# A change to a kernel

A Trainium2 kernel in raw Bass. Each change is traced through the code before it is run; then its result is given, and at the end why.

## The inputs

From the reference program:

~~~python
kernel_name = 'mk_recurrent_d1_jaxref_r8_ce7b84'
~~~

The reference program's inputs, by name, type and shape:

~~~text
L0_attn_x: float32 [8, 512, 128]
L0_attn_A: float32 [64, 64]
L0_attn_dt_A: float32 []
L0_attn_B_w: float32 [64, 128]
L0_attn_B_b: float32 [64]
L0_attn_C_w: float32 [64, 128]
L0_attn_C_b: float32 [64]
L0_attn_D_w: float32 [128, 64]
L0_attn_D_b: float32 [128]
L0_attn_conv_w: float32 [128, 1, 3]
L0_attn_conv_b: float32 [128]
L0_attn_gate_w: float32 [256, 128]
L0_attn_gate_b: float32 [256]
L0_attn_ln_in_g: float32 [128]
L0_attn_ln_in_b: float32 [128]
L0_attn_ln_st_g: float32 [64]
L0_attn_ln_st_b: float32 [64]
L0_ffn_ln_gamma: float32 [128]
L0_ffn_ln_beta: float32 [128]
L0_ffn_abel_w: float32 [128, 128]
L0_ffn_abel_b: float32 [128]
L0_ffn_moe_gate_w: float32 [128, 8]
L0_ffn_moe_gate_b: float32 [8]
L0_ffn_ew1: float32 [8, 128, 256]
L0_ffn_eb1: float32 [8, 256]
L0_ffn_ew2: float32 [8, 256, 128]
L0_ffn_eb2: float32 [8, 128]
L0_ffn_gens: float32 [3, 128, 128]
L0_ffn_gc_w: float32 [256, 1]
L0_ffn_gc_b: float32 [1]
~~~

## The kernel

This version passes the check below. Parts that the changes do not touch are left out, as marked.

~~~python
from contextlib import ExitStack
import concourse.bass as bass
from concourse import mybir
ALU = mybir.AluOpType
ACT = mybir.ActivationFunctionType
AX_X = mybir.AxisListType.X
F32 = mybir.dt.float32
BF16 = mybir.dt.bfloat16
I32 = mybir.dt.int32
P = 128
EPS = 1e-5
SCALE_STEPS = 5
TAYLOR = 10
UNROLL = 8
ROWS = 128
HALVES = 2
SEG = 16
ROUNDS = 5
RECORDS = 5
OUT_PLACES = 5
FIRST_STEP = 12
MAGIC_ROUNDS = 2
TOLERANCE = 1e-5
ROOT_TOLERANCE = 4e-4
NEWTON_ROUNDS = 2
ds = bass.ds
ROOT_SCALE = 0.375 ** 0.5
ROOT_MAGIC = float(0x5F3759DF - 3051435)
ROOT_LINEAR = -1.25 / ROOT_SCALE
ROOT_CONST = 1.875
MAGIC_LINEAR = -1.2512444 / ROOT_SCALE
MAGIC_CONST = 1.87624543
def build(nc, I, out):
    NB, T, H = I["L0_attn_x"].shape
    S = I["L0_attn_A"].shape[0]
    E, _, F = I["L0_ffn_ew1"].shape
    NROT = I["L0_ffn_gens"].shape[0]
    K = F // P
    SUB = T // P
    NS = NB * SUB
    L = T // SEG
    W = P + 1
    RECORD = F + K * W + K + (W + 1) // 2
    Q = NS // HALVES
    HALF_TILES = Q * P * 2 // ROWS + E - 1
    HALF_ROWS = HALF_TILES * ROWS
    TILES = HALVES * HALF_TILES
    RW = P + 1
    JUNK = HALF_ROWS + 1
    CHUNK = 3
# ... lines 51 to 53 left out
    with ExitStack() as ctx:
        sems = {}
        def sem(name):
            if name not in sems:
                sems[name] = ctx.enter_context(nc.semaphore(name))
            return sems[name]
        def sb(name, shape, dt=F32):
            return ctx.enter_context(nc.sbuf_tensor(name, shape, dt))
        banks = [ctx.enter_context(nc.psum_tensor(f"bank{i}", [P, 512], F32)) for i in range(8)]
# ... lines 63 to 67 left out
        earlier = sb("earlier", [P, P])
# ... lines 69 to 125 left out
        def fields(record):
            return (record[:, 0:F], [record[:, F + k * W:F + (k + 1) * W] for k in range(K)], record[:, F + K * W:F + K * W + K], record[:, F + K * W + K:].bitcast(BF16)[:, 0:W])
# ... lines 128 to 132 left out
        eb2_parts = nc.dram_tensor("eb2_parts", (E, 3, (W + 1) // 2), F32).ap()
# ... lines 134 to 140 left out
        X = sb("X", [P, NS, P])
# ... lines 142 to 149 left out
        CT = xaT[:, :, 0:2 * P].rearrange("p b (m n) -> p b m n", n=P)
# ... lines 151 to 162 left out
        XE, XT, EX, ET = (desk[:, i * 512:(i + 1) * 512].rearrange("p (m n) -> p m n", m=4) for i in range(4))
# ... lines 164 to 167 left out
        def buf(i):
            return fx[:, i * 512:(i + 1) * 512].rearrange("p (s h) -> p s h", s=SUB)
# ... lines 170 to 176 left out
        sorted_rows = [nc.dram_tensor(f"sorted_rows{h}", (HALF_ROWS, RW), F32).ap() for h in range(HALVES)]
        token_rows = [nc.dram_tensor(f"token_rows{h}", (JUNK + 2 * Q * P, W), F32).ap() for h in range(HALVES)]
        N_W = 21
# ... lines 180 to 205 left out
        def per_expert(ap):
            return ap.unsqueeze(2).broadcast_to([P, NS, E])
        def conv_tile(n):
            return xaT[:, n, :].rearrange("p (k n) -> p k n", k=SUB)
        def front_sync(sp):
            def load(dst, src, name="weights_loaded"):
                sp.dma_start(dst, src).then_inc(sem(name), 16)
            def as_col(name):
                return I[name].rearrange("(p a) -> p a", a=1)
# ... lines 215 to 259 left out
            def table(ins):
                tables[0] += 1
                ins.then_inc(sem("table"), 1)
                pool.wait_ge(sem("table"), tables[0])
            def ones_where(out, base, compare):
                table(pool.memset(out, 0.0))
                return pool.affine_select(out=out, in_=out, compare_op=compare, fill=1.0, base=base, pattern=[[-1, P]], channel_multiplier=1)
# ... lines 267 to 299 left out
            def bias_step(ins):
                bias_steps.append(ins)
                ins.then_inc(sem("bias_parts"), 1)
                pool.wait_ge(sem("bias_parts"), len(bias_steps))
            def own(i, shape):
                return ident[0:3, i:i + 1].unsqueeze(2).broadcast_to([3] + shape)
# ... lines 306 to 334 left out
        def front_tensor(pe):
            def z_transposes(n):
                pe.wait_ge(sem("z_ready"), n + 1)
                if n >= 2:
                    pe.wait_ge(sem("zT_used"), n - 1)
                for s in range(SUB):
                    t = pe.transpose(banks[7 * (n % 2)][:, s * P:(s + 1) * P], z_rows[:, n * SUB + s, :], ident[:, :])
                t.then_inc(sem("zT"), 1)
            def ew2_transposes(q):
                if q == 0:
                    pe.wait_ge(sem("ew2_loaded"), 16)
                for i in range(4):
                    t = pe.transpose(banks[3 + q][:, i * P:(i + 1) * P], ew2[:, 2 * q + i // K, i % K, :], ident[:, :])
                t.then_inc(sem("ew2_T"), 1)
            def gate_in(i):
                pe.wait_ge(sem("conv"), i + 1)
                if i < 2:
                    pe.wait_ge(sem("ew2T_copied"), i + 1)
                else:
                    pe.wait_ge(sem("gate_read"), i - 1)
                pe.matmul(banks[3 + i % 2][:, :], gate_wT[:, 1, :], xaT[:, conv_order[i], :], start=True, stop=True).then_inc(sem("gate_in"), 1)
            def tokens_product(bank, src, w, i, name):
                g = group_order[i]
                for k in range(8):
                    x = src[:, 2 * g + k // 4, (k % 4) * P:(k % 4 + 1) * P]
                    t = pe.matmul(banks[bank][:, k * S:(k + 1) * S], x, w, start=True, stop=True)
                t.then_inc(sem(name), 1)
            def B_product(i):
                pe.wait_ge(sem("gated"), min(2 * i + 3, NB))
                if i >= 2:
                    pe.wait_ge(sem("B_copied"), i - 1)
                elif i == 0:
                    pe.wait_ge(sem("ew2T_copied"), 3)
                    pe.wait_ge(sem("B_centred"), 1)
                tokens_product(5 * (1 - i % 2), gi, B_wT[:, :], i, "B_proj")
            def ew2_rotation(e):
                if e >= 2:
                    pe.wait_ge(sem("ew2r_ready"), e - 1)
                for k in range(K):
                    t = pe.matmul(banks[1 + e % 2][:, k * W:(k + 1) * W], ew2T[:, e, k, :], Rall[:, :], start=True, stop=True)
                t.then_inc(sem("ew2_rotated"), 1)
            def router(n):
                if n == 0:
                    pe.wait_ge(sem("small_loaded"), 32)
                    pe.wait_ge(sem("ew2T_copied"), 4)
                pe.wait_ge(sem("zT_used"), n + 1)
                for q in range(n * SUB, (n + 1) * SUB):
                    x = xT[:, n, (q % SUB) * P:(q % SUB + 1) * P]
                    t = pe.matmul(banks[6][:, q * E:(q + 1) * E], x, router_w[:, :], start=True, stop=True)
                t.then_inc(sem("router"), 1)
# ... lines 385 to 419 left out
            for k in range(SCALE_STEPS):
# ... lines 421 to 432 left out
                elif k == 3:
                    z_transposes(7)
                else:
                    gate_in(0)
                if k == 1:
# ... lines 438 to 485 left out
        def front_scalar(act):
# ... lines 487 to 490 left out
            def ew2_copy(q):
                act.wait_ge(sem("ew2_T"), q + 1)
                act.copy(ew2T[:, 2 * q:2 * q + 2, :, :], banks[3 + q][:, :].rearrange("p (e k f) -> p e k f", e=2, k=K)).then_inc(sem("ew2T_copied"), 1)
            def affine(n):
                act.wait_ge(sem("zT"), n + 1)
                z = banks[7 * (n % 2)][:, :]
                act.activation(xpad[:, n * SUB + 1:(n + 1) * SUB + 1, :], z.rearrange("p (k n) -> p k n", k=SUB), ACT.Identity,
                               bias=col["ln_in_b"], scale=col["ln_in_g"]).then_inc(sem("affine"), 1)
                act.activation(xT[:, n, :], z, ACT.Identity, bias=col["ln_beta"], scale=col["ln_gamma"]).then_inc(sem("zT_used"), 1)
            def conv_centre(i):
                n = conv_order[i]
                act.wait_ge(sem("affine"), n + 1)
                act.activation(conv_tile(n), xpad[:, n * SUB + 1:(n + 1) * SUB + 1, :], ACT.Identity, bias=col["conv_b"], scale=conv_w1)\
                   .then_inc(sem("conv_centre"), 1)
            def gate(i):
                act.wait_ge(sem("gate_in"), i + 1)
                act.activation(gi[:, conv_order[i], :], banks[3 + i % 2][:, :], ACT.Tanh, scale=0.5, bias=half_gate_b).then_inc(sem("gate_read"), 1)
            def rotated_copy(e):
                act.wait_ge(sem("ew2_rotated"), e + 1)
                act.copy(experts[:, e, F:F + K * W], banks[1 + e % 2][:, 0:K * W]).then_inc(sem("ew2r_ready"), 1)
# ... lines 511 to 534 left out
            for k in range(SCALE_STEPS + 1):
                if k == 0:
                    act.wait_ge(sem("exp_T"), 1)
                else:
                    act.wait_ge(sem("square_T"), k)
                act.copy(ET[:, :, :], banks[2][:, :].rearrange("p (m n) -> p m n", m=4)).then_inc(sem("squared_T"), 1)
# ... lines 541 to 577 left out
        def front_vector(dve):
            steps = {"norm_step": 0, "matrix_step": 0, "routing_step": 0}
            def step(ins, name):
                steps[name] += 1
                ins.then_inc(sem(name), 1)
                dve.wait_ge(sem(name), steps[name])
            def stats(n):
                if n % 2 == 0:
                    dve.wait_ge(sem("x_loaded"), 64)
                for s in range(SUB):
                    t = dve.bn_stats(st[:, n * SUB + s, :], X[:, n * SUB + s, :])
                t.then_inc(sem("stats"), 1)
            def z_tile(n):
                for s in range(SUB):
                    q = n * SUB + s
                    t = dve.tensor_scalar(z_rows[:, q, :], X[:, q, :], rz[:, q:q + 1], nmz[:, q:q + 1], ALU.mult, ALU.add)
                t.then_inc(sem("z_ready"), 1)
            def conv(*tiles):
                for i in tiles:
# ... lines 597 to 600 left out
                    elif n == 0:
                        dve.wait_ge(sem("edges"), 4)
                    else:
                        dve.wait_ge(sem("affine"), n + 2)
                    o = conv_tile(n)
# ... lines 606 to 613 left out
            def gated(i):
                n = conv_order[i]
                dve.wait_ge(sem("gate_read"), i + 1)
                dve.scalar_tensor_tensor(out=gi[:, n, :], in0=gi[:, n, :], scalar=1.0, in1=xaT[:, n, :], op0=ALU.add, op1=ALU.mult).then_inc(sem("gated"), 1)
            def B_copy(i):
                g = group_order[i]
                dve.wait_ge(sem("B_proj"), i + 1)
                dve.tensor_tensor(Dv[:, g * 8:g * 8 + 8, :], banks[5 * (1 - i % 2)][:, :].rearrange("p (k n) -> p k n", n=S),
                                  bias_all[:, 2, :].unsqueeze(1).broadcast_to([P, 8, S]), ALU.add).then_inc(sem("B_copied"), 1)
            def norm_statistics(part):
# ... lines 624 to 632 left out
                elif part == 1:
# ... lines 634 to 637 left out
                    dve.scalar_tensor_tensor(out=nm1, in0=mean, scalar=-1.0, in1=r1, op0=ALU.mult, op1=ALU.mult)
                else:
                    dve.wait_ge(sem("std_ready"), 2)
                    step(dve.reciprocal(rz, tmp), "norm_step")
# ... lines 642 to 661 left out
            for k in range(TAYLOR - 1, 0, -1):
# ... lines 663 to 667 left out
                elif k == 2:
                    z_tile(0)
                else:
                    z_tile(1)
                dve.wait_ge(sem("taylor_product"), TAYLOR - k)
# ... lines 673 to 678 left out
            for k in range(SCALE_STEPS):
# ... lines 680 to 683 left out
                elif k == 3:
                    z_tile(7)
                else:
                    conv(0)
                dve.wait_ge(sem("square_T"), k + 1)
# ... lines 689 to 717 left out
            def largest(logits, m, r, onehot, chosen):
                step(dve.tensor_reduce(m, logits, AX_X, ALU.max), "routing_step")
                step(dve.tensor_tensor(onehot, logits, per_expert(m), ALU.is_equal), "routing_step")
                step(dve.tensor_tensor(onehot, onehot, rank[:, :, :], ALU.mult), "routing_step")
                step(dve.tensor_reduce(r, onehot, AX_X, ALU.max), "routing_step")
                step(dve.tensor_tensor(chosen, rank[:, :, :], per_expert(r), ALU.is_equal), "routing_step")
# ... lines 724 to 788 left out
        def first_start(dve):
            dve.wait_ge(sem("drive_sum"), 1)
            dve.tensor_scalar(kept_old, banks[1][:, 0:S], 1.0 / (8 * P), None, ALU.mult).then_inc(sem("mean_drive"), 1)
            dve.wait_ge(sem("mean_drive"), 1)
            square(dve, q_now, kept_old).then_inc(sem("norm"), 1)
            dve.wait_ge(sem("norm"), 1)
            first_guess(dve, 1)
            cubic(dve, y_now, z_now, y_now, "root", 1, MAGIC_LINEAR, MAGIC_CONST)
            dve.wait_ge(sem("root"), 1)
            dve.tensor_scalar(start_now, kept_old, y_now, None, ALU.mult).then_inc(sem("state"), 1)
# ... lines 799 to 818 left out
        HALF = UNROLL // 2
        PER = L + 1
        PER0 = L - FIRST_STEP + 1
        BASE = PER0 + (ROUNDS - 1) * PER
        def turns(r):
            return PER0 + (r - 1) * PER if r else 0
        def roots_before(r):
            return PER0 + (r - 1) * L if r else 1
        psY, psS, psF = banks[0][:, 0:S], banks[0][:, S:3 * S], banks[0][0:1, 3 * S:3 * S + P]
        psN, psN2, psK = banks[0][:, S:2 * S], banks[0][:, 2 * S:3 * S], banks[0][:, 5 * S:6 * S]
        def state(r, k):
            return Wst[:, k, :] if r == ROUNDS - 1 else ring[:, k % UNROLL, :]
        def cubic(dve, out, z, y, name, count, linear=ROOT_LINEAR, const=ROOT_CONST):
            dve.scalar_tensor_tensor(out=w_now, in0=z, scalar=linear, in1=z, op0=ALU.add, op1=ALU.mult).then_inc(sem("root_w"), 1)
            dve.wait_ge(sem("root_w"), count)
            dve.scalar_tensor_tensor(out=out, in0=w_now, scalar=const, in1=y, op0=ALU.add, op1=ALU.mult).then_inc(sem(name), 1)
        def square(dve, q, prev):
            return dve.tensor_tensor_reduce(sqj[:, :], prev, prev, ROOT_SCALE / S, ROOT_SCALE * EPS, ALU.mult, ALU.add, q)
        def first_guess(dve, count):
            dve.tensor_scalar(y_now.bitcast(I32), q_now.bitcast(I32), -0.5, ROOT_MAGIC, ALU.mult, ALU.add).then_inc(sem("root_y"), 1)
            dve.wait_ge(sem("root_y"), count)
            dve.scalar_tensor_tensor(out=z_now, in0=y_now, scalar=y_now, in1=q_now, op0=ALU.mult, op1=ALU.mult).then_inc(sem("root_z"), 1)
            dve.wait_ge(sem("root_z"), count)
        def root(dve, r, k, prev):
            turn = roots_before(r) + k - (0 if r else FIRST_STEP)
            rho = Rho[:, k:k + 1]
            if r < MAGIC_ROUNDS:
# ... lines 846 to 848 left out
                cubic(dve, rho, z_now, y_now, "root", turn, MAGIC_LINEAR, MAGIC_CONST)
            else:
                z = z_all[:, k:k + 1]
                dve.tensor_tensor_reduce(sqj[:, :], prev, prev, guess_scale[:, k:k + 1], guess_eps[:, k:k + 1], ALU.mult, ALU.add, z)\
                   .then_inc(sem("norm"), 1)
                dve.wait_ge(sem("norm"), turn)
                if r < ROUNDS - NEWTON_ROUNDS:
                    cubic(dve, rho, z, rho, "root", turn)
                else:
                    dve.scalar_tensor_tensor(out=rho, in0=z, scalar=1.5, in1=rho, op0=ALU.add, op1=ALU.mult).then_inc(sem("root"), 1)
        def vector_step(dve, r, k, while_waiting):
            first = 0 if r else FIRST_STEP
            turn = turns(r) + k - first + 1
            prev = state(r, k - 1) if k > first else start_now
            dve.wait_ge(sem("state"), turn)
            dve.transpose(wT[:, :], prev).then_inc(sem("state_T"), 1)
            if k == first:
                while_waiting()
                if r == ROUNDS - 1:
                    dve.wait_ge(sem(f"scattered{HALVES - 1}"), 16 * 2 * Q)
                dve.wait_ge(sem("product"), turn)
# ... lines 870 to 877 left out
        def vector_boundary(dve, r):
# ... lines 879 to 883 left out
            dve.tensor_scalar(ends[:, :], last, Rho[:, L:L + 1], None, ALU.mult).then_inc(sem("state_T"), 1)
            if MAGIC_ROUNDS - 1 <= r < ROUNDS - 1:
                unit = ROOT_SCALE if r + 1 < ROUNDS - NEWTON_ROUNDS else -0.5
                dve.scalar_tensor_tensor(out=guess_scale[:, 1:], in0=Rho[:, 1:], scalar=unit / S, in1=Rho[:, 1:], op0=ALU.mult, op1=ALU.mult)
                dve.scalar_tensor_tensor(out=guess_eps[:, 1:], in0=Rho[:, 1:], scalar=unit * EPS, in1=Rho[:, 1:], op0=ALU.mult, op1=ALU.mult)\
                   .then_inc(sem("guess"), 1)
            dve.wait_ge(sem("product"), turn)
            if r < 2:
                dve.tensor_copy(kept_old if r == 0 else secant_y, psN2)
                if r == 1:
                    dve.tensor_copy(new_old, psN)
                dve.tensor_copy(start_now, psN).then_inc(sem("state"), 1)
            elif r < ROUNDS - 1:
                dve.wait_ge(sem("secant"), 7 * (r - 2) + 5)
                dve.tensor_tensor_reduce(sqk[:, :], secant_x, psN2, x_inverse, x_offset, ALU.mult, ALU.add, x_factor).then_inc(sem("secant"), 1)
# ... lines 899 to 903 left out
                dve.scalar_tensor_tensor(out=start_now, in0=secant_y, scalar=x_factor, in1=psN, op0=ALU.mult, op1=ALU.add).then_inc(sem("state"), 1)
            else:
                dve.tensor_tensor(gaps[:, 0:S], psN, start_now, ALU.subtract).then_inc(sem("gap"), 1)
            if MAGIC_ROUNDS - 1 <= r < ROUNDS - 1:
                dve.wait_ge(sem("guess"), r - MAGIC_ROUNDS + 2)
        def secant_part(dve, r, k):
# ... lines 910 to 932 left out
        def vector_check(dve):
            dve.tensor_scalar(gaps[:, S:S + L], z_all[:, 1:L + 1], -2.0 * TOLERANCE / ROOT_TOLERANCE, -TOLERANCE / ROOT_TOLERANCE, ALU.mult, ALU.add)\
               .then_inc(sem("gap"), 1)
            dve.memset(ends[:, :], 0.0).then_inc(sem("cleared"), 1)
            dve.wait_ge(sem("gap"), 2)
            dve.tensor_scalar(below[:, :], gaps[:, :], TOLERANCE, None, ALU.is_le).then_inc(sem("check"), 1)
            dve.wait_ge(sem("check"), 1)
            dve.scalar_tensor_tensor(out=gaps[:, :], in0=gaps[:, :], scalar=-TOLERANCE, in1=below[:, :], op0=ALU.is_ge, op1=ALU.mult).then_inc(sem("check"), 1)
            dve.wait_ge(sem("check"), 2)
            dve.tensor_reduce(close[:, 0:1], gaps[:, :], AX_X, ALU.min).then_inc(sem("close_col"), 1)
        def vector_verdict(dve):
            dve.wait_ge(sem("close_row"), 1)
            dve.tensor_reduce(close1[:, 0:1], psF, AX_X, ALU.min).then_inc(sem("check"), 1)
            dve.wait_ge(sem("check"), 3)
            dve.tensor_copy(agreed[:, :], close1[:, 0:1]).then_inc(sem("agreed"), 1)
        def tensor_step(pe, turn):
            pe.wait_ge(sem("state_T"), turn)
            pe.sem_inc(sem("tick"), 1)
            for c in range(2):
                for a in range(4):
                    q = slice(32 * a, 32 * a + 32)
                    t = pe.matmul(psY[q], wT[q, 32 * c:32 * c + 32], Mrep[q, c, :], start=(c == 0), stop=(c == 1))
            t.then_inc(sem("product"), 1)
        def tensor_boundary(pe, turn):
            pe.wait_ge(sem("state_T"), turn)
            pe.matmul(psN, shift[:, :], ends[:, :], start=True, stop=True)
            pe.matmul(psN2, shift2[:, :], ends[:, :], start=True, stop=True).then_inc(sem("product"), 1)
        def vector_round(dve, r):
            def step(turn, count, prev, u, d):
                dve.wait_ge(sem("state"), turn)
                dve.transpose(wT[:, :], prev).then_inc(sem("state_T"), 1)
                exact_root(count, prev, rs[:, u:u + 1])
                dve.wait_ge(sem("product"), turn)
                dve.scalar_tensor_tensor(out=ring[:, u, :], in0=psY, scalar=rs[:, u:u + 1], in1=d, op0=ALU.mult, op1=ALU.add)\
                   .then_inc(sem("state"), 1)
# ... lines 968 to 1014 left out
        def tensor_round(pe, r):
            with pe.Fori(0, L // UNROLL) as j:
                for u in range(UNROLL):
                    tensor_step(pe, BASE + r * PER + j * UNROLL + u + 1)
            tensor_boundary(pe, BASE + r * PER + PER)
        def pool_round(pool, r):
            with pool.Fori(0, L // UNROLL) as j:
                for h in range(2):
                    at = j * UNROLL + h * HALF
                    part = slice(h * HALF, (h + 1) * HALF)
                    pool.wait_ge(sem("state"), BASE + r * PER + j * UNROLL + (h + 1) * HALF + 1)
                    pool.tensor_copy(Wst[:, ds(at, HALF), :], ring[:, part, :]).then_inc(sem("stored"), 1)
                    pool.tensor_copy(Rho[:, ds(at, HALF)], rs[:, part]).then_inc(sem("stored"), 1)
        def fallback(eng, one_round, redo):
            eng.wait_ge(sem("agreed"), 1)
            settled = eng.value_load(agreed[0:1, 0:1], min_val=0, max_val=1)
            with eng.If(settled < 1):
                if one_round is not None:
                    with eng.Fori(0, SEG) as r:
                        one_round(eng, r)
                redo(eng)
            eng.end_ifs()
        bank_in, bank_pre, bank_side = banks[5], banks[6], banks[7]
        gates = gi.rearrange("p b (s h) -> p b s h", s=SUB)
        abel = xT.rearrange("p b (s h) -> p b s h", s=SUB)
        outb = abel
        neg_half = sb("neg_half", [P, P])
        diagonals = experts[:, :, :].rearrange("p e r -> p (e r)")[:, 0:NB // HALVES * SUB * 2 * P]\
            .rearrange("p (n s j h) -> p n s j h", n=NB // HALVES, s=SUB, j=2)
        STEPS = (L - FIRST_STEP) + (ROUNDS - 1) * L
        def round_of(t):
            r, k = divmod(t + FIRST_STEP, L)
            return r, k, t + 1 + r
        LAST = STEPS - L
        SLOTS = TILES + 3
        FIRST_SLOT = 20
        SLOT_AT = {}
# ... lines 1052 to 1055 left out
        LAST_SLOT = max(SLOT_AT)
        ABEL_AT = {0: 0, 4: 1, 8: 2, 12: 3, 16: 4, 25: 5, 43: 6, 61: 7}
        GATE_AT = {1: 0, 5: 1, 9: 2, 13: 3, 17: 4, 31: 5, 49: 6, 67: 7}
        ROWS_AT = {3: 0, 7: 1, 11: 2, 15: 3, 19: 4, 37: 5, 55: 6, 73: 7}
        C_AT = {79: 0, 85: 1, 91: 2, 97: 3, 103: 4, 109: 5, 115: 6, 121: 7}
        SCATTER_LEAD = 12
        SCATTERS_AT = {t: (2, 1, 2, 1, 2)[t % 5] for t in range(20)}
# ... lines 1063 to 1065 left out
        MIX_AT = [79, 86, 93, 100, 122, 127, 132, 137]
        VALUES_PER_STEP = 2
        SUMMED = NB // HALVES
        def hidden_bank(g):
            return banks[1 + g % 2][:, 0:F]
        def out_bank(g):
            return banks[3 + g % 2][:, 0:W]
        def record_of(g):
            return fields(record[:, g % RECORDS])
        def value_steps(n):
            return MIX_AT[n] + 5, MIX_AT[n] + 5 + (3 * SUB + VALUES_PER_STEP - 1) // VALUES_PER_STEP
        def factors_before(n):
            return 5 * min(n, SUMMED) + 4 * max(n - SUMMED, 0)
        def summed_bank(n):
            return banks[1 + n - SUMMED]
        def factors(n):
            at = gains[:, n % 2]
            return (at[:, 0:2, :].rearrange("p a s -> p (a s)").rearrange("p (s j) -> p s j", j=2), at[:, 2, :], at[:, 3, :],
                    at[:, 4:6, :].rearrange("p a s -> p (a s)").rearrange("p (s j) -> p s j", j=2), at[:, 6, :])
        def factor_part(dve, n, part):
# ... lines 1086 to 1093 left out
            elif part == 2:
                dve.wait_ge(sem("factor"), factors_before(n) + 2)
                dve.wait_ge(sem("abel_rows"), n + 1)
                dve.tensor_tensor(u, u, dot_h[:, mine], ALU.add).then_inc(sem("factor"), 1)
            elif n >= SUMMED:
                dve.wait_ge(sem("mix_tanh"), n + 1)
                dve.tensor_scalar(rest_g, th, 1.0, None, ALU.add).then_inc(sem("factor"), 1)
            else:
                dve.wait_ge(sem("mix_tanh"), n + 1)
                dve.scalar_tensor_tensor(out=a, in0=th.unsqueeze(2).broadcast_to([P, SUB, 2]), scalar=1.0, in1=weights[:, mine, :],
                                         op0=ALU.add, op1=ALU.mult).then_inc(sem("factor"), 1)
                dve.tensor_scalar(rest_g, th, -0.5, 0.5, ALU.mult, ALU.add).then_inc(sem("factor"), 1)
        def value_part(dve, n, i):
# ... lines 1107 to 1114 left out
            if part < 2:
                t = dve.scalar_tensor_tensor(out=v[:, s, :], in0=pulls[:, n % 4, s, part, 0:P], scalar=a[:, s, part:part + 1], in1=v[:, s, :],
                                             op0=ALU.mult, op1=ALU.add)
                if s == SUB - 1:
                    t.then_inc(sem("value_part"), 1)
            else:
                t = dve.scalar_tensor_tensor(out=v[:, s, :], in0=abel[:, n, s, :], scalar=rest_g[:, s:s + 1], in1=v[:, s, :],
                                             op0=ALU.mult, op1=ALU.add)
                if s == SUB - 1:
                    t.then_inc(sem("ffn"), 1)
        def base_part(dve, n):
            dve.wait_ge(sem("mix_rows"), n + 1)
            dve.tensor_tensor(values[n % 4], values[n % 4], abel[:, n], ALU.add).then_inc(sem("base"), 1)
        def summed_part(dve, n, s):
            _, _, _, _, twice_g = factors(n)
            v = values[n % 4]
            if s == 0:
                dve.wait_ge(sem("factor"), factors_before(n) + 4)
                dve.wait_ge(sem("base"), n - SUMMED + 1)
                dve.wait_ge(sem("summed"), n - SUMMED + 1)
            t = dve.scalar_tensor_tensor(out=v[:, s, :], in0=summed_bank(n)[:, s * P:(s + 1) * P], scalar=twice_g[:, s:s + 1], in1=v[:, s, :],
                                         op0=ALU.mult, op1=ALU.add)
            if s == SUB - 1:
                t.then_inc(sem("ffn"), 1)
        def silu_part(dve, n):
            dve.wait_ge(sem("silu"), n + 1)
            v = values[n % 4]
            dve.scalar_tensor_tensor(out=v, in0=silus[n % 2], scalar=1.0, in1=v, op0=ALU.add, op1=ALU.mult).then_inc(sem("activated"), 1)
        def gate_part(dve, n):
            if n >= SUMMED:
                dve.wait_ge(sem("silu"), n + 1)
                dve.scalar_tensor_tensor(out=gates[:, n], in0=gates[:, n], scalar=1.0, in1=silus[n % 2], op0=ALU.add, op1=ALU.mult).then_inc(sem("mixed"), 1)
                return
            dve.wait_ge(sem("activated"), n + 1)
            dve.scalar_tensor_tensor(out=gates[:, n], in0=gates[:, n], scalar=1.0, in1=values[n % 4], op0=ALU.add, op1=ALU.mult).then_inc(sem("mixed"), 1)
# ... lines 1150 to 1172 left out
        def scalar_mix(act, n, t):
# ... lines 1174 to 1176 left out
            def x_rows(first, end):
                for s in range(first, end):
                    q = n * SUB + s
                    i = act.activation(v[:, s, :], X[:, q, :], ACT.Identity, scale=r1[:, q:q + 1], bias=nm1[:, q:q + 1])
                if end == SUB:
                    i.then_inc(sem("mix_rows"), 1)
# ... lines 1183 to 1193 left out
                act.wait_ge(sem("mixed"), n - SUMMED + 1)
# ... lines 1195 to 1200 left out
            elif n >= SUMMED and at == 8:
                act.wait_ge(sem("ffn"), n + 1)
                if n - 2 >= SUMMED:
                    act.wait_ge(sem("mixed"), n - 1)
                else:
                    act.wait_ge(sem("activated"), n - 1)
                act.activation(silus[n % 2], v, ACT.Silu).then_inc(sem("silu"), 1)
            elif n < SUMMED and t == value_steps(n)[1]:
                act.wait_ge(sem("ffn"), n + 1)
                if n >= 2:
                    act.wait_ge(sem("activated"), n - 1)
                act.activation(silus[n % 2], v, ACT.Tanh, scale=0.5).then_inc(sem("silu"), 1)
        def state_rows(n):
            return Wst[:, n * SUB:(n + 1) * SUB, :]
        def normalise(eng, again, n):
            r = Rho[:, n * SUB + 1:(n + 1) * SUB + 1]
            eng.tensor_tensor(state_rows(n), state_rows(n), r.unsqueeze(2).broadcast_to([P, SUB, S]), ALU.mult).then_inc(sem("normalised"), 1)
        def normalise_rows(act, n):
            act.wait_ge(sem("root"), roots_before(ROUNDS - 1) + (n + 1) * SUB)
            for q in range(n * SUB, (n + 1) * SUB):
                t = act.activation(Wst[:, q, :], Wst[:, q, :], ACT.Identity, scale=Rho[:, q + 1:q + 2])
            t.then_inc(sem("normalised"), 1)
        def state_transposes(pe, again, n):
            pe.wait_ge(sem("normalised"), NB * again + n + 1)
            if again or n:
                pe.wait_ge(sem("state_affine"), NB * again + n)
            else:
                pe.wait_ge(sem("rows_T"), TILES)
            for i in range(2):
                q = 2 * n + i
                t = pe.transpose(bank_in[:, i * P:(i + 1) * P], Wst[:, 2 * q:2 * q + 2, :].rearrange("p k n -> p (k n)"), ident[:, :])
            t.then_inc(sem("cs_T"), 1)
        def state_affine(act, again, n):
            act.wait_ge(sem("cs_T"), NB * again + n + 1)
            act.activation(csT[:, 2 * n:2 * n + 2, :], bank_in[:, 0:2 * P].rearrange("p (k n) -> p k n", k=2), ACT.Identity,
                           scale=col["ln_st_g"], bias=col["ln_st_b"]).then_inc(sem("state_affine"), 1)
        def scaled_by_C(dve, again, n):
            dve.wait_ge(sem("state_affine"), NB * again + n + 1)
            cs = csT[:, 2 * n:2 * n + 2, :]
            dve.tensor_tensor(cs, cs, CT[:, n], ALU.mult).then_inc(sem("csT"), 1)
        def ssm_bank(n):
            return (bank_side, bank_pre)[n % 2]
        def ssm_product(pe, again, n):
            pe.wait_ge(sem("csT"), NB * again + n + 1)
            if again or n >= 2:
                pe.wait_ge(sem("gated_ssm"), NB * again + n - 1)
            else:
                pe.wait_ge(sem("CT_copied"), NB)
            o = ssm_bank(n)
            pe.matmul(o[:, :], ones3[:, :], D_b3, start=True, stop=False)
            for s in range(SUB):
                t = pe.matmul(o[:, s * P:(s + 1) * P], csT[:, 2 * n + s // 2, :], D_wT[:, s % 2, :], start=False, stop=(s == SUB - 1))
            t.then_inc(sem("ssm"), 1)
        def gated_ssm(dve, again, n):
            dve.wait_ge(sem("ssm"), NB * again + n + 1)
            if not again:
                dve.wait_ge(sem("mixed"), n + 1)
            dve.scalar_tensor_tensor(out=outb[:, n], in0=ssm_bank(n)[:, :].rearrange("p (s h) -> p s h", s=SUB), scalar=0.25 if n < SUMMED else 0.5,
                                     in1=gates[:, n], op0=ALU.mult, op1=ALU.mult).then_inc(sem("gated_ssm"), 1)
        def residual(pool, again, n):
            pool.wait_ge(sem("gated_ssm"), NB * again + n + 1)
            pool.tensor_tensor(outb[:, n], outb[:, n], X[:, n * SUB:(n + 1) * SUB, :], ALU.add).then_inc(sem("final_rows"), 1)
        def store(sp, again, n):
            sp.wait_ge(sem("final_rows"), NB * again + n + 1)
            sp.dma_start(out.rearrange("b (q k) h -> (b q) k h", k=L)[:, n * SUB:(n + 1) * SUB, :], outb[:, n]).then_inc(sem("out_stored"), 16)
        def vector_redo(dve):
            dve.wait_ge(sem("out_stored"), 16 * NB)
            for n in range(NB):
                normalise(dve, 1, n)
            for n in range(NB):
                scaled_by_C(dve, 1, n)
                gated_ssm(dve, 1, n)
        def tensor_redo(pe):
            for n in range(NB):
                state_transposes(pe, 1, n)
                if n:
                    ssm_product(pe, 1, n - 1)
            ssm_product(pe, 1, NB - 1)
        def scalar_redo(act):
            for n in range(NB):
                state_affine(act, 1, n)
        def pool_redo(pool):
            for n in range(NB):
                residual(pool, 1, n)
        def store_redo(sp):
            for n in range(NB):
                store(sp, 1, n)
            sp.wait_ge(sem("out_stored"), 16 * NB * 2)
        def summed_at(t):
            for n in range(SUMMED, NB):
                if 0 <= t - MIX_AT[n] < SUB:
                    return n, t - MIX_AT[n]
            return None
        def tail_at(t, first):
            n, off = divmod(t - LAST - first, SUB)
            return n if off == 0 and 0 <= n < NB else None
        with nc.Block() as block:
            @block.tensor
            def _(pe):
                def abel_pre(n):
                    if n:
                        pe.wait_ge(sem("abel_rows"), n)
                    pe.matmul(bank_pre[:, :], abel_in[:, :], xT[:, n, :], start=True, stop=True).then_inc(sem("abel_pre"), 1)
                def gate_pre(n):
                    if n:
                        pe.wait_ge(sem("abel_rows"), n)
                    pe.matmul(bank_side[:, :], ones3[:, :], gate_b3, start=True, stop=False)
                    for s in range(SUB):
                        t = pe.matmul(bank_side[:, s * P:(s + 1) * P], xaT[:, n, s * P:(s + 1) * P], gate_wT[:, 0, :], start=False, stop=(s == SUB - 1))
                    t.then_inc(sem("gate_pre"), 1)
                def abel_transposes(n):
                    pe.wait_ge(sem("abel"), n + 1)
                    pe.wait_ge(sem("gate"), n + 1)
                    for s in range(SUB):
                        o = bank_pre[:, s * W:(s + 1) * W] if s < SUB - 1 else bank_side[:, 0:W]
                        t = pe.matmul(o, abel_now[:, s, :], ident_gc[:, :], start=True, stop=True)
                    t.then_inc(sem("abel_T"), 1)
                def C_proj(n):
                    pe.wait_ge(sem("abel_rows"), NB)
                    if n:
                        pe.wait_ge(sem("CT_copied"), n)
                    pe.matmul(bank_side[:, :], C_wT[:, :, :].rearrange("p a n -> p (a n)"), xaT[:, n, :], start=True, stop=True).then_inc(sem("C_proj"), 1)
                def rows_transpose(g):
                    if g % CHUNK == 0:
                        c = g // CHUNK
                        pe.wait_ge(sem(f"rows_in{c % 3}"), 16 * (c // 3 + 1))
                    if g:
                        pe.wait_ge(sem("rows_T"), g)
                    pe.transpose(bank_in[:, 0:P], rows_in[:, g % (3 * CHUNK), 0:P], ident[:, :]).then_inc(sem("rows_seen"), 1)
                def layer1(g):
                    w, _, _, _ = record_of(g)
                    pe.wait_ge(sem(f"record{g % RECORDS}"), 16 * (g // RECORDS + 1))
                    pe.wait_ge(sem("rows_T"), g + 1)
                    for k in range(K):
                        t = pe.matmul(hidden_bank(g)[:, k * P:(k + 1) * P], w[:, k * P:(k + 1) * P], rows_T[:, g % 2, :], start=True, stop=True)
                    t.then_inc(sem("pre_hidden"), 1)
                def layer2(g):
                    _, w, _, bias = record_of(g)
                    pe.wait_ge(sem("hidden"), g + 1)
                    if g >= 2:
                        pe.wait_ge(sem("rows_copied_out"), g - 1)
                    o = out_bank(g)
                    for k in range(K):
                        pe.matmul(o, hidden[:, g % 2, k, :], w[k], start=(k == 0), stop=False)
                    pe.matmul(o, ones_all3[:, :], bias, start=False, stop=True).then_inc(sem("rows_done"), 1)
                def summed_rows(n, s):
                    if s == 0:
                        pe.wait_ge(sem(f"pulled{n % 4}"), 16 * (n // 4 + 1))
                    if (n, s) == (SUMMED, 0):
                        pe.wait_ge(sem("neg_half"), 1)
                        pe.wait_ge(sem("hidden"), TILES)
                        pe.wait_ge(sem("rows_copied_out"), TILES)
                    pe.wait_ge(sem("diagonal"), (n - SUMMED) * SUB + s + 1)
                    o = summed_bank(n)[:, s * P:(s + 1) * P]
                    pe.matmul(o, neg_half[:, :], abel[:, n, s, :], start=True, stop=False)
                    for j in range(2):
                        t = pe.matmul(o, diagonals[:, n - SUMMED, s, j, :], pulls[:, n % 4, s, j, 0:P], start=False, stop=(j == 1))
                    if s == SUB - 1:
                        t.then_inc(sem("summed"), 1)
                def keep_warm(times, bank):
                    for _ in range(times):
                        pe.matmul(banks[bank][:, :], ones_all3[:, :], bias_all3[:, 1].rearrange("p s h -> p (s h)"), start=True, stop=True)
                front_tensor(pe)
                pe.wait_ge(sem("eb2_copied"), 1)
                pe.wait_ge(sem("ew2r_ready"), E)
                pe.wait_ge(sem("bias3_ready"), 1)
                pe.wait_ge(sem("sort_tables"), 1)
                pe.wait_ge(sem("weights_loaded"), 16 * N_W)
                keep_warm(12, 2)
                for t in range(STEPS):
                    r, k, turn = round_of(t)
                    if r == ROUNDS - 2 and k == 0:
                        pe.wait_ge(sem("state_T"), turn)
                        pe.matmul(psK, shift[:, :], start_now, start=True, stop=True)
                    tensor_step(pe, turn)
                    if t < FIRST_SLOT and t not in ABEL_AT and t not in GATE_AT and t not in ROWS_AT:
                        keep_warm(2, 2)
                    elif t > LAST_SLOT and t not in C_AT and tail_at(t, 6) is None and tail_at(t, 9) is None and summed_at(t) is None:
                        if t >= MIX_AT[NB - 1]:
                            pe.wait_ge(sem("ffn"), SUMMED + 1)
                        keep_warm(4, 4 if MIX_AT[SUMMED] <= t < MIX_AT[NB - 1] else 1)
                    if t in SLOT_AT:
                        j = SLOT_AT[t]
                        if 2 <= j < TILES + 2:
                            layer1(j - 2)
                        if j < TILES:
                            rows_transpose(j)
                        if j >= 3:
                            layer2(j - 3)
                    if t in ABEL_AT:
                        abel_pre(ABEL_AT[t])
                    if t in GATE_AT:
                        gate_pre(GATE_AT[t])
                    if t in ROWS_AT:
                        abel_transposes(ROWS_AT[t])
                    if t in C_AT:
                        C_proj(C_AT[t])
                    if summed_at(t) is not None:
                        summed_rows(*summed_at(t))
                    n = tail_at(t, 6)
                    if n is not None:
                        state_transposes(pe, 0, n)
                    n = tail_at(t, 9)
                    if n is not None:
                        ssm_product(pe, 0, n)
                    if k == L - 1:
                        tensor_boundary(pe, turn + 1)
                state_transposes(pe, 0, NB - 1)
                ssm_product(pe, 0, NB - 2)
                pe.wait_ge(sem("close_col"), 1)
                pe.transpose(psF, close[:, 0:1], ident[:, :]).then_inc(sem("close_row"), 1)
                ssm_product(pe, 0, NB - 1)
                fallback(pe, tensor_round, tensor_redo)
            @block.scalar
            def _(act):
                def C_rows(n):
                    act.wait_ge(sem("C_proj"), n + 1)
                    for a in range(2):
                        half = slice(a * S, (a + 1) * S)
                        t = act.activation(CT[half, n, :, :], bank_side[half, :].rearrange("p (m a h) -> p m a h", m=2, a=2)[:, :, a, :],
                                           ACT.Identity, bias=C_b_col[half])
                    t.then_inc(sem("CT_copied"), 1)
                def abel_gelu(n):
                    act.wait_ge(sem("abel_pre"), n + 1)
                    if n:
                        act.wait_ge(sem("abel_T"), n)
                    act.activation(abel_now, bank_pre[:, :].rearrange("p (s h) -> p s h", s=SUB), ACT.Gelu, bias=abel_b_col).then_inc(sem("abel"), 1)
                def gate_tanh(n):
                    act.wait_ge(sem("gate_pre"), n + 1)
                    act.activation(gi[:, n, :], bank_side[:, :], ACT.Tanh, scale=0.5).then_inc(sem("gate"), 1)
                def abel_copies(n):
                    act.wait_ge(sem("abel_T"), n + 1)
                    three = bank_pre[:, 0:3 * W].rearrange("p (s w) -> p s w", w=W)
                    q = n * SUB
                    act.copy(abel[:, n, 0:3, :], three[:, :, 0:P])
                    act.copy(abel[:, n, 3, :], bank_side[:, 0:P])
                    act.activation(dot_h[:, q:q + 3], three[:, :, P], ACT.Identity, scale=0.5, bias=half_gc_b)
                    act.activation(dot_h[:, q + 3:q + 4], bank_side[:, P:W], ACT.Identity, scale=0.5, bias=half_gc_b).then_inc(sem("abel_rows"), 1)
                def rows_transposed(g):
                    act.wait_ge(sem("rows_seen"), g + 1)
                    if g >= 2:
                        act.wait_ge(sem("pre_hidden"), g - 1)
                    act.activation(rows_T[:, g % 2, :], bank_in[:, 0:P], ACT.Identity, scale=col["ln_gamma"], bias=col["ln_beta"]).then_inc(sem("rows_T"), 1)
                def gelus(g):
                    _, _, bias, _ = record_of(g)
                    act.wait_ge(sem("pre_hidden"), g + 1)
                    if g >= 2:
                        act.wait_ge(sem("rows_done"), g - 1)
                    for k in range(K):
                        t = act.activation(hidden[:, g % 2, k, :], hidden_bank(g)[:, k * P:(k + 1) * P], ACT.Gelu, bias=bias[:, k:k + 1])
                    t.then_inc(sem("hidden"), 1)
                def rows_copied(g):
                    act.wait_ge(sem("rows_done"), g + 1)
                    if g >= OUT_PLACES:
                        act.wait_ge(sem(f"rows_out{g % OUT_PLACES}"), 16 * (g // OUT_PLACES))
                    act.copy(rows_out[:, g % OUT_PLACES, :], out_bank(g)).then_inc(sem("rows_copied_out"), 1)
                front_scalar(act)
                act.wait_ge(sem("weights_ready"), 1)
                act.activation(neg_half[:, :], ident[:, :], ACT.Identity, scale=-0.5).then_inc(sem("neg_half"), 1)
                for t in range(STEPS + 12):
                    if t in SLOT_AT:
                        j = SLOT_AT[t]
                        if 2 <= j < TILES + 2:
                            gelus(j - 2)
                        if j < TILES:
                            rows_transposed(j)
                        if j >= 3:
                            rows_copied(j - 3)
                    if t in ABEL_AT:
                        abel_gelu(ABEL_AT[t])
                    if t in GATE_AT:
                        gate_tanh(GATE_AT[t])
                    if t in ROWS_AT:
                        abel_copies(ROWS_AT[t])
                    if t in C_AT:
                        C_rows(C_AT[t])
                    for n in range(NB):
                        scalar_mix(act, n, t)
                    n = tail_at(t, 5)
                    if n is not None and n < NB - 1:
                        normalise_rows(act, n)
                    n = tail_at(t, 6)
                    if n is not None:
                        state_affine(act, 0, n)
                fallback(act, None, scalar_redo)
            @block.vector
            def _(dve):
                def while_waiting(t):
                    for n in range(NB):
                        vector_mix(dve, n, t)
                    n = tail_at(t, 8)
                    if n is not None:
                        scaled_by_C(dve, 0, n)
                    n = tail_at(t, 11)
                    if n is not None:
                        gated_ssm(dve, 0, n)
                    n = tail_at(t, 12)
                    if n is not None:
                        residual(dve, 0, n)
                front_vector(dve)
                first_start(dve)
                for t in range(STEPS):
                    r, k, turn = round_of(t)
                    vector_step(dve, r, k, lambda: while_waiting(t))
                    secant_part(dve, r, k)
                    if k == L - 1:
                        vector_boundary(dve, r)
                normalise(dve, 0, NB - 1)
                scaled_by_C(dve, 0, NB - 2)
                vector_check(dve)
                scaled_by_C(dve, 0, NB - 1)
                for t in range(STEPS, STEPS + 12):
                    for n in range(NB):
                        vector_mix(dve, n, t)
                vector_verdict(dve)
                residual(dve, 0, NB - 3)
                gated_ssm(dve, 0, NB - 2)
                residual(dve, 0, NB - 2)
                gated_ssm(dve, 0, NB - 1)
                residual(dve, 0, NB - 1)
                fallback(dve, vector_round, vector_redo)
            @block.gpsimd
            def _(pool):
                def scatter(i):
                    h, i = divmod(i, 2 * Q)
                    q, j = h * Q + i // 2, i % 2
                    pool.indirect_dma_start(sorted_rows[h], bass.IndirectOffsetOnAxis(ap=slots[:, j, q:q + 1], axis=0), sort_rows[:, q, :], None)\
                        .then_inc(sem(f"scattered{h}"), 16)
                def row_numbers(c):
                    mine = slice(c * CHUNK, (c + 1) * CHUNK)
                    here = slice((c % 3) * CHUNK, (c % 3 + 1) * CHUNK)
                    pool.wait_ge(sem(f"rows_in{c % 3}"), 16 * (c // 3 + 1))
                    pool.tensor_tensor(token_rows_i[:, mine], row_numbers_in[:, here].squeeze(2), row_shift_i[:, mine], ALU.add)\
                        .then_inc(sem("token_rows"), 1)
                def rows_back(g):
                    h = g // HALF_TILES
                    pool.wait_ge(sem("token_rows"), g // CHUNK + 1)
                    pool.wait_ge(sem("rows_copied_out"), g + 1)
                    pool.indirect_dma_start(token_rows[h], bass.IndirectOffsetOnAxis(ap=token_rows_i[:, g:g + 1], axis=0), rows_out[:, g % OUT_PLACES, :], None)\
                        .then_inc(sem(f"rows_out{g % OUT_PLACES}"), 16)
                front_gpsimd(pool)
                pool.sem_inc(sem("stored"), 2)
                pool.wait_ge(sem("rows_cleared"), 16 * HALVES)
                pool.wait_ge(sem("slots_ready"), 1)
                for i in range(SCATTER_LEAD):
                    scatter(i)
                sent = SCATTER_LEAD
                for t in range(STEPS):
                    r, k, turn = round_of(t)
                    j = SLOT_AT.get(t - 1)
                    paced = sem("state_T") if r < MAGIC_ROUNDS else sem("product")
                    if j is not None and 3 <= j:
                        pool.wait_ge(paced, turn)
                        rows_back(j - 3)
                    for _ in range(SCATTERS_AT.get(t, 0)):
                        pool.wait_ge(paced, turn)
                        scatter(sent)
                        sent += 1
                    j = SLOT_AT.get(t)
                    if j is not None and j < TILES and j % CHUNK == 0:
                        if j == 0:
                            pool.wait_ge(sem("tiles_known"), 2)
                        row_numbers(j // CHUNK)
                fallback(pool, pool_round, pool_redo)
            @block.sync
            def _(sp):
                def fetch(g):
                    e = sp.value_load(expert_of[0:1, g:g + 1], min_val=0, max_val=E - 1)
                    if g >= RECORDS:
                        sp.wait_ge(sem("rows_done"), g - RECORDS + 1)
                    sp.dma_start(record[:, g % RECORDS], experts[:, ds(e, 1), :].squeeze(1)).then_inc(sem(f"record{g % RECORDS}"), 16)
                def load_rows(c):
                    h, t = divmod(c * CHUNK, HALF_TILES)
                    if t == 0:
                        sp.wait_ge(sem(f"scattered{h}"), 16 * 2 * Q)
                    if c >= 3:
                        sp.wait_ge(sem("rows_seen"), (c - 2) * CHUNK)
                        sp.wait_ge(sem("token_rows"), c - 2)
                    at = (c % 3) * CHUNK
                    sp.dma_start(rows_in[:, at:at + CHUNK, :], sorted_rows[h][t * ROWS:(t + CHUNK) * ROWS, :].rearrange("(c p) h -> p c h", p=P))\
                      .then_inc(sem(f"rows_in{c % 3}"), 16)
                def pull(n):
                    h, i = divmod(n, NB // HALVES)
                    if i == 0:
                        for p in range(OUT_PLACES):
                            done = len(range(p, (h + 1) * HALF_TILES, OUT_PLACES))
                            sp.wait_ge(sem(f"rows_out{p}"), 16 * done)
                    if n >= 4:
                        sp.wait_ge(sem("ffn"), n - 3)
                    first = JUNK + i * 2 * T
                    sp.dma_start(pulls[:, n % 4], token_rows[h][first:first + 2 * T, :].rearrange("(p s j) w -> p s j w", p=P, j=2)).then_inc(sem(f"pulled{n % 4}"), 16)
                front_sync(sp)
                sp.wait_ge(sem("ew1_loaded"), 16)
                sp.wait_ge(sem("ew2r_ready"), E)
                sp.wait_ge(sem("eb2_stored"), 32)
                sp.wait_ge(sem("slots_ready"), 1)
                sp.wait_ge(sem("tiles_known"), 2)
                for g in range(RECORDS):
                    fetch(g)
                for c in range(3):
                    load_rows(c)
                for g in range(TILES):
                    if g + RECORDS < TILES:
                        fetch(g + RECORDS)
                    if g % CHUNK == 0 and g // CHUNK + 3 < TILES // CHUNK:
                        load_rows(g // CHUNK + 3)
                    if g == HALF_TILES + 5:
                        for n in range(NB // HALVES):
# ... lines 1609 to 1615 left out
_INS = ["L0_attn_x", "L0_attn_A", "L0_attn_dt_A", "L0_attn_B_w", "L0_attn_B_b", "L0_attn_C_w", "L0_attn_C_b", "L0_attn_D_w",
# ... lines 1617 to 1620 left out
def kernel(**inputs):
# ... lines 1622 to 1626 left out
    arrays, I = {}, {}
    for name in _INS:
# ... lines 1629 to 1632 left out
        I[name] = nc.dram_tensor(f"in_{name}", a.shape, _mybir.dt.from_np(a.dtype), kind="ExternalInput").ap()
    out = nc.dram_tensor("out_0", inputs["L0_attn_x"].shape, _mybir.dt.float32, kind="ExternalOutput").ap()
# ... lines 1635 to 1638 left out
~~~

## The check

Each version is built for the chip and then run in the instruction-level simulator with its race detector on. The run must end, and the outputs must be finite and agree with the reference within bounds. A version can fail by a data race, a semaphore race, a deadlock, NaN or inf, wrong values, a read of memory that it has not written, or a refusal by the build. The simulator fills memory that was never written with NaN and refuses most reads of bytes that still belong to an earlier tile. The race detector takes semaphore waits and drains, with what follows from them, as order. Queue order serves between TensorE's matmuls and transposes, except in the row-tile case below; on another engine it does not order a compute instruction's write after an earlier compute instruction's read, whatever the distance. It also counts as data races, when nothing orders them, two engines on one PSUM bank and 32-partition quadrant, reads included; two matmuls from different row tiles of one tiling mode into one bank and quadrant; and two Pool instructions in which different Q7 cores both read or both write the same 16 partitions, the cores being counted from each operand's start partition. A wait on an engine's compute instruction covers its earlier compute instructions. Most reads of SBUF or PSUM bytes last written under another tensor's name are refused, padding included.

## Change 1, to the kernel above

~~~diff
--- before.py
+++ after.py
@@ -1404,7 +1404,15 @@
                     if n is not None:
                         ssm_product(pe, 0, n)
                     if k == L - 1:
+                        if 0 < r < ROUNDS - 1:
+                            pe.wait_ge(sem("abel_rows"), sum(at <= t for at in ROWS_AT))
+                            if r < 3:
+                                pe.wait_ge(sem("abel"), sum(at <= t for at in ABEL_AT))
+                        if r < ROUNDS - 1:
+                            keep_warm(3, 6 if r else 2)
                         tensor_boundary(pe, turn + 1)
+                        if r < ROUNDS - 1:
+                            keep_warm(5, 6 if r else 2)
                 state_transposes(pe, 0, NB - 1)
                 ssm_product(pe, 0, NB - 2)
                 pe.wait_ge(sem("close_col"), 1)
~~~

### Trace

1. The diff has one hunk, in the tensor block at `if k == L - 1`.
   - Before the boundary, for r = 1..3, it adds a wait on `abel_rows`, and for r = 1, 2 a wait on `abel`.
   - For r = 0..3 it adds `keep_warm(3, ...)` before `tensor_boundary` and `keep_warm(5, ...)` after it. These go into bank 2 when r = 0 and bank 6 otherwise.
   - Each `keep_warm` matmul covers all 512 columns of its bank, reads `ones_all3` and `bias_all3[:, 1]`, and has no increment.

2. Sizes. `ABEL_AT` has 8 entries, so NB = 8. A conv tile is a whole bank of 512 columns, so T = 512, SUB = 4 and L = 32. STEPS = 20 + 4·32 = 148 and LAST = 116. With `divmod(t + 12, 32)`, round ends fall at t = 19, 51, 83, 115 and 147. The last has r = 4 and gets nothing.

3. t = 19, bank 2. Could another engine still be reading it? Step 18 is in none of the three tables, so `keep_warm(2, 2)` already writes this bank there, and `keep_warm(12, 2)` did so before the loop. That came after `ew2r_ready >= E`, which covers the front's rotated copies of banks 1 and 2. The ET copies of bank 2 precede those products in their use of the bank. The next user is `hidden_bank` (banks 1 and 2) from `layer1`, at step 20 or later since FIRST_SLOT = 20. Its ACT reader waits for `pre_hidden`, which a later PE matmul raises. No reader of bank 2 exists in the window.

4. t = 51, bank 6 = `bank_pre`. The printed steady-state ACT readers are `abel_gelu` and `abel_copies`.
   - `ROWS_AT` keys 3, 7, 11, 15, 19, 37 are <= 51, so the wait is `abel_rows >= 6`. That increment sits on the last activation of `abel_copies(5)`, and a wait on it covers the earlier bank reads on that engine.
   - `ABEL_AT` keys up to 43 count 7, so the wait is `abel >= 7`, meaning `abel_gelu(6)` has read its product.
   Does destroying bank 6 then lose data? `abel_transposes(6)` at t = 55 reads `abel_now` from SBUF and overwrites the bank. `gate_pre(6)` at t = 49 lives in bank 7, which is untouched. Nothing live is lost.

5. t = 83: the counts are 8 and 8. The last abel step is 61 and the last rows step is 73, so every read of bank 6 is covered. t = 115: `abel_rows >= 8`. Is the missing `abel` wait at r = 3 a hole? Each `abel_rows` follows its gelu on ACT, and PE already waited for `abel >= 8` at t = 83. It is closed.

6. The next bank 6 user after 115 is `ssm_product` for odd n. `tail_at(t, 9)` gives n = 0 at 125 and n = 1 at 129. Its reader `gated_ssm` waits for `ssm`. C projections use bank 7 and state transposes bank 5. The front's router output was also in bank 6, but `abel_pre(0)` overwrote it at t = 0, and `abel_rows` values of 6 and above come long after that.

7. Can the new waits deadlock? At t = 51 they need ACT to pass its steps 37 and 43. ACT there waits for `abel_pre`, `abel_T` and slot products issued by PE at the same or earlier steps. `rows_copied(g)` also waits for `rows_out` of g - 5, whose Pool scatter is paced by a turn of an earlier slot plus one. The record and row loads depend on earlier slots' semaphores. At t = 83 and 115 the required ACT work is at t <= 73, ahead of the first MIX step 79. Nothing required hangs on a later PE instruction. The slot map itself is left out (lines 1052 to 1055), but it is shared by PE and ACT.

8. Do the added matmuls break accumulation or tiling? `start=True` clears only its own bank's bits. No group is open in banks 2 or 6 at a round end: summed groups begin at 122 in banks 1 to 4, and tensor_step's group is in bank 0. The small-K operand shares a bank only with full 128-row matmuls, whose tiling mode differs. `psK`, `psN`, `psN2` stay in bank 0, and `product` is still raised by the second boundary matmul.

9. Are the operands written? The pre-loop waits include `bias3_ready` and `weights_loaded`, and the same matmul already runs from there to the late steps, while `layer2` keeps reading `ones_all3`. fp32 output of 512 columns fits one bank. The semaphore waits are thresholds on counters that only ACT raises in order, so no alternative increment can meet them.

10. Weighing: the riskiest access is the bank 6 write at t = 51, between gelu(6) and its transposes. It is closed by `pe.wait_ge(sem("abel"), ...)` with value 7 and `abel_rows` with value 6. No fault was found, so a pass is forecast. The residual doubt lies in the left-out slot map and front lines.

Verdict before the run: it passes the check (chance of passing: 93 in 100).

### Result

The version passed the check. It also gave the right result on a Trainium2 chip.

## Why change 1 passed

A near version failed with a data race:

~~~text
PsumBankConflict: PSUM bank conflict (core 0): DVE READ(bank6) and the earlier PE WRITE(bank6) both use PSUM bank 6, partitions 0-31, and nothing orders them: the earlier instruction is PE instruction #2182 and engine DVE is only synchronized with PE instructions through #2165.
Prior Instruction I-3147 :  PE Matmult out=[dt.float32@bank6_set:[[512, 128], [1, 512]]] in=[dt.bfloat16@bias3_set+512:[[1024, 128], [1, 512]], dt.bfloat16@ones3_set:[[128, 128], [1, 128]]] start_tensor_calc=True stop_tensor_calc=True tile_size=(128, 128) tile_position=(0, 0) 
[cut]
~~~

From that version to this one:

~~~diff
--- before.py
+++ after.py
@@ -1405,9 +1405,10 @@
                         ssm_product(pe, 0, n)
                     if k == L - 1:
-                        if r:
+                        if 0 < r < ROUNDS - 1:
                             pe.wait_ge(sem("abel_rows"), sum(at <= t for at in ROWS_AT))
                             if r < 3:
                                 pe.wait_ge(sem("abel"), sum(at <= t for at in ABEL_AT))
-                        keep_warm(3, 6 if r else 2)
+                        if r < ROUNDS - 1:
+                            keep_warm(3, 6 if r else 2)
                         tensor_boundary(pe, turn + 1)
                         if r < ROUNDS - 1:
~~~

The change could most easily have broken at the last round end. There t = 147 and r = 4, and bank 6 no longer carries Abel data. `ssm_bank` returns `bank_pre` for odd n. With `tail_at(t, 9)`, `ssm_product` for n = 5 is issued at t = 145 into bank 6. With `tail_at(t, 11)`, DVE's `gated_ssm` for n = 5 reads it at t = 147. The added waits cover only `abel_rows` and `abel`, so they say nothing about that reader.

The near version had `if r:` and an unguarded `keep_warm(3, 6 if r else 2)`, so three matmuls wrote bank 6 there. The message names a DVE read of bank6 and an earlier PE write from `ones3_set` and `bias3_set`. DVE was synchronized only through #2165, while the write was #2182. The pair is likely `gated_ssm` for n = 5 and those matmuls. Apart from the race, they could overwrite the product before it is read.

`if r < ROUNDS - 1:` keeps them out. At t = 51, 83 and 115 the bank's readers are ACT's `abel_gelu` and `abel_copies`. Waits of (`abel_rows`, `abel`) = (6, 7), (8, 8) and (8, none) cover these, and the first odd `ssm_product` comes at t = 129. The deciding rule comes from the message and the PSUM skill page: two engines on one bank and quadrant need an order.

The trace in hindsight. Steps 4 to 6 decided it: the recounted waits hold, and the odd `ssm_product` calls start at 129. Step 2 says the last round end "gets nothing" but never examines what would be live there; the near version shows that this guard matters. Step 8 is false in "The small-K operand shares a bank only with full 128-row matmuls, whose tiling mode differs": the message prints `[[128, 128], [1, 128]]` for the ones operand, so 128 rows, with tile_size (128, 128), the same full mode. That mode leaves no row-tile conflict, so the conclusion stands. Steps 3 and 7 rest partly on left-out front lines and the slot map; the pass settles those doubts for the simulator, and the chip run gave the right result.

To carry over. When warm-up matmuls are added into a PSUM bank at several points of a schedule, list at each point, the last included, which product sits in the bank and which engine has still to read it. A wait chosen for the bank's earlier role does not cover its later one.
